# A change to a kernel

A Trainium2 kernel in raw Bass. Each change is traced through the code before it is run; then its result is given, and at the end why.

## The inputs

From the reference program:

~~~python
kernel_name = 'mk_recurrent_d1_jaxref_r4_6bab86'
~~~

The reference program's inputs, by name, type and shape:

~~~text
L0_attn_x: float32 [2, 2048, 256]
L0_attn_in_proj_w: float32 [1024, 256]
L0_attn_conv_w: float32 [512, 4]
L0_attn_conv_b: float32 [512]
L0_attn_x_proj_w: float32 [48, 512]
L0_attn_dt_proj_w: float32 [512, 16]
L0_attn_dt_proj_b: float32 [512]
L0_attn_A_log: float32 [512, 16]
L0_attn_D: float32 [512]
L0_attn_out_proj_w: float32 [256, 512]
L0_attn_mlp_w1: float32 [1024, 256]
L0_attn_mlp_w2: float32 [256, 1024]
L0_ffn_gate_w: float32 [256, 8]
L0_ffn_gate_b: float32 [8]
L0_ffn_w1: float32 [8, 256, 1024]
L0_ffn_b1: float32 [8, 1024]
L0_ffn_w2: float32 [8, 1024, 256]
L0_ffn_b2: float32 [8, 256]
~~~

## The kernel

This version passes the check below. Parts that the changes do not touch are left out, as marked.

~~~python
from contextlib import ExitStack
import concourse.bass as bass
from concourse import mybir
F32 = mybir.dt.float32
I32 = mybir.dt.int32
ALU = mybir.AluOpType
ACT = mybir.ActivationFunctionType
AX_X = mybir.AxisListType.X
P = 128
BATCH, SEQ, DM = 2, 2048, 256
DI = 2 * DM
NS = 16
RK = 16
XD = RK + 2 * NS
TAPS = 4
NE, HID = 8, 1024
BT = 512
NB = BATCH * SEQ // BT
NT = BT // P
AT = NB * NT
KC = DM // P
DC = DI // P
HC = HID // P
SLOTS = 256
TILES = (2 * BATCH * SEQ + NE * (SLOTS - 1)) // SLOTS
ZTILES = TILES + 1
# ... lines 27 to 34 left out
P_XPROJ = P_GATE + KC * NE
P_END = P_XPROJ + DC * XD
W1_COLS = KC * HID + HC
# ... lines 38 to 44 stand in the diff
           "DT0": 42, "DT1": 44, "DT2": 46, "DT3": 48, "SPE": 49, "SPL": 50, "DTA0": 51, "DTU0": 51,
           "DTA1": 54, "DTU1": 54}
STEPS_C = {"YE0": 38, "YE1": 38, "LOADN": 60, "Z0": 41, "Z1": 45,
# ... lines 48 to 66 stand in the diff
def events():
    out = [[] for _ in range(NK + 2 * BASE_STEP + 200)]
    for k in range(NK):
        out[k].append(("S", "STEP", k))
    for g in range(NB):
        out[1 + R_STEP * g] += [("R", "TX%d0" % g, None), ("R", "TX%d1" % g, None)]
        out[1 + R_STEP * g + R_STEP].append(("R", "LG%d" % g, None))
    for i in range(8):
        out[R_AT + i + (i > 3)].append(("R", "RO%d" % i, None))
# ... lines 76 to 83 stand in the diff
        for name, at in STEPS_A.items():
# ... lines 85 to 91 stand in the diff
    out[M_FROM].append(("M", "START", None))
    spent = 0
    for k in range(M_FROM, M_TO):
# ... lines 95 to 99 left out
    return [(k, *e) for k, slot in enumerate(out) for e in sorted(slot, key=lambda e: rank[e[0]])]
EVENTS = events()
def program(engine):
# ... lines 103 to 109 stand in the diff
        table[key] = (bank, count[bank])
        count[bank] += 1
    for kind, name, i in PROLOGUE + program("pe"):
# ... lines 113 to 119 stand in the diff
            take(key, 1 if name[3] == "0" else 3)
        elif key == ("R", "LG0", None):
            take(("R", "LG", None), 2)
        elif kind == "R" and name == "BL":
            take(key, 3)
        elif kind == "M" and name == "START":
# ... lines 126 to 131 stand in the diff
USES = bank_uses()
def mamba_moe(nc, x, params, weights, w_dt, moe1, moe2, moe_b2, gate_b, mlp, out, bc_rows, xn_rows, s_rows,
              slot_x, slot_y):
    with ExitStack() as ctx:
        def sb(name, shape, dtype=F32):
            return ctx.enter_context(nc.sbuf_tensor(name, shape, dtype))
        def sem(name):
            return ctx.enter_context(nc.semaphore(name))
# ... lines 140 to 142 left out
        w_out = wts[:, KC * 2 * DI:].rearrange("p (k n) -> p k n", k=DC)
        wdt = sb("wdt", [RK, DI])
        wm = sb("wm", [P, KC * HID + HC * DM])
# ... lines 146 to 164 stand in the diff
        xb = sb("xb", [P, NT, DM])
        xc = sb("xc", [P, 2, DC, BT])
        dt = sb("dt", [P, 2, DC, BT])
        dtu = sb("dtu", [P, 2, DC, BT])
        xdT = sb("xdT", [XD, BT])
        th = sb("th", [P, 2, BT])
        halo = sb("halo", [P, 2, DC, TAPS - 1])
        carry = sb("carry", [P, 2, NS * DC])
# ... lines 173 to 179 stand in the diff
        ms = sb("ms", [P, AT])
        cms = sb("cms", [P, NT])
        croot = sb("croot", [P, NT])
        eps = sb("eps", [P, 1])
        slots = sb("slots", [P, 2, AT], I32)
        gates = sb("gates", [P, 2, AT])
        eid = sb("eid", [P, ZTILES], I32)
        cmp, tie = wm[:, 0:AT * NE * NE], wm[:, AT * NE * NE:2 * AT * NE * NE]
        xs_flat = xs[:, :, :, :].rearrange("p b r d -> p (b r d)")
        ys_flat = ys[:, :, :, :].rearrange("p b r d -> p (b r d)")
        xsT_flat = xsT[:, :, :].rearrange("p k t -> p (k t)")
        xnT = (th, ys_flat.rearrange("p (k t) -> p k t", k=KC))
        AE = AT * NE
        lg, prob, rank, sel = (xs_flat[:, i * AE:(i + 1) * AE] for i in range(4))
# ... lines 194 to 202 left out
        ends = x1_flat[:, ENDS:ENDS + NE]
        base_ = x1_flat[:, BASE:BASE + NE]
        steps = x1_flat[:, STEPS:STEPS + 16]
# ... lines 206 to 215 stand in the diff
        params_in = sem("params_in")
        wm_in = sem("wm_in")
        consts = sem("consts")
        full_ = [sem("full%d" % i) for i in range(4)]
        free_ = [sem("free%d" % i) for i in range(4)]
        x_in = [sem("x_in%d" % g) for g in range(NB)]
# ... lines 222 to 227 left out
        zero_out = sem("zero_out")
        router = sem("router")
        router_exp = sem("router_exp")
        routed = sem("routed")
        scattered = sem("scattered")
        xa_in = sem("xa_in")
# ... lines 234 to 239 left out
        b_out = sem("b_out")
# ... lines 241 to 245 left out
        cb_in = [sem("cb_in%d" % i) for i in range(4)]
        decay_ready = sem("decay_ready")
        dbu_ready = sem("dbu_ready")
        scanned = sem("scanned")
        hc_ready = sem("hc_ready")
        carried = sem("carried")
        summed = sem("summed")
        y_acc = sem("y_acc")
        y_free = sem("y_free")
# ... lines 255 to 262 left out
        s_out = sem("s_out")
        w1_in = sem("w1_in")
        w2_in = sem("w2_in")
        xs_in = [sem("xs_in0"), sem("xs_in1")]
# ... lines 267 to 277 stand in the diff
        xn_t = xn_rows.rearrange("(m p t) d -> m p (t d)", p=P, t=NT)
        s_t = s_rows.rearrange("(m p t) d -> m p (t d)", p=P, t=NT)
        slot_x_t = slot_x.rearrange("(i p r) d -> i p (r d)", p=P, r=2)
# ... lines 281 to 285 left out
        def flat3(ap):
            return ap.rearrange("p t d -> p (t d)")
        def bank(key):
            return prod[:, USES[key][0], :]
        def full(eng, key):
            b, u = USES[key]
            eng.wait_ge(full_[b], u + 1)
        def free(eng, key):
            b, u = USES[key]
            if u:
                eng.wait_ge(free_[b], u)
        def read_out(eng, key):
            b, u = USES[key]
            eng.wait_ge(free_[b], u + 1)
        def is_full(key):
# ... lines 301 to 307 stand in the diff
            return xn_all[:, g * NT:(g + 1) * NT, :]
        def unit(v):
            return v // (2 * NS), v // NS % 2, v % NS
# ... lines 311 to 326 stand in the diff
                for norm in L_AFTER.get(name, ()):
                    do("L", norm, None)
            do("S", "FIRST", None)
# ... lines 330 to 333 left out
        def _(sp):
            sp.dma_start(x_dst(0), x_t[0, 0]).then_inc(x_in[0], 16)
# ... lines 336 to 339 left out
            for g in range(1, NB):
                sp.dma_start(x_dst(g), x_t[g // 2, g % 2]).then_inc(x_in[g], 16)
            def load_first(i):
                e = sp.value_load(eid[0:1, i:i + 1], min_val=0, max_val=NE - 1)
                sp.dma_start(w1[:, :], moe1[bass.ds(e, 1)].rearrange("a p n -> p (a n)")).then_inc(w1_in, 16)
            def load_second(i):
# ... lines 346 to 352 stand in the diff
                n, h, s = unit(v)
                if h == 0 and s == 0:
                    sp.wait_ge(b_out, n * 16 + 16)
                if v >= 4:
                    sp.wait_ge(dbu_ready, v - 3)
                sp.dma_start(bb[:, v % 4, :], bc_rows[n * 2 * NS + s, :].partition_broadcast(P)).then_inc(bb_in[v % 4], 16)
            def load_c(v):
                n, h, s = unit(v)
                if h == 0 and s == 0:
                    sp.wait_ge(b_out, n * 16 + 16)
                if v >= 4:
# ... lines 364 to 375 stand in the diff
                        load_c(i // 2 + 2)
                elif kind == "L" and name == "XN":
                    for g in range(NB):
                        sp.wait_ge(xn_ready, g * NT + NT)
                        sp.dma_start(xn_t[g], flat3(xn_all[:, g * NT:(g + 1) * NT, :])).then_inc(xn_out, 16)
                elif kind == "R" and name == "RO7":
                    sp.wait_ge(routed, 2)
                    sp.dma_start(wm[:, :], mlp).then_inc(wm_in, 16)
                elif kind == "A" and name == "LOADX" and i >= 1:
# ... lines 385 to 414 stand in the diff
                        load_first(0)
                        load_rows(0)
# ... lines 417 to 421 left out
                    elif name == "NEXT" and i < TILES - 1:
                        full(sp, ("M", "DN1", i))
                        load_second(i + 1)
# ... lines 425 to 431 stand in the diff
        @block.gpsimd
        def _(pool):
            def iota(dst, pattern, cm=0):
                nc.gpsimd.iota(dst, pattern, base=0, channel_multiplier=cm,
                               allow_small_or_imprecise_dtypes=True).then_inc(consts, 1)
            nc.gpsimd.memset(ident[:, :], 0.0).then_inc(consts, 1)
            nc.gpsimd.memset(below[:, :], 0.0).then_inc(consts, 1)
            nc.gpsimd.memset(earlier, 0.0).then_inc(consts, 1)
            nc.gpsimd.memset(seg, 1.0).then_inc(consts, 1)
# ... lines 441 to 443 left out
            nc.gpsimd.affine_select(out=below[:, :], in_=below[:, :], compare_op=ALU.is_ge, fill=1.0,
                                    base=0, pattern=[[-1, P]], channel_multiplier=1).then_inc(consts, 1)
            e3 = earlier.rearrange("p (e f) -> p e f", e=NE)
            nc.gpsimd.affine_select(out=e3, in_=e3, compare_op=ALU.is_ge, fill=1.0,
                                    base=0, pattern=[[-1, NE], [1, NE]], channel_multiplier=0).then_inc(consts, 1)
            nc.gpsimd.memset(seg.rearrange("p (e t) -> p e t", e=NE)[:, :, 0:1], 0.0).then_inc(consts, 1)
            nc.gpsimd.memset(ones[:, :], 1.0).then_inc(consts, 1)
            nc.gpsimd.memset(zeros, 0.0).then_inc(consts, 1)
            iota(steps, [[SLOTS, 16]])
# ... lines 453 to 464 stand in the diff
                        out=slot_x, out_offset=bass.IndirectOffsetOnAxis(ap=slots[:, k, j:j + 1], axis=0),
                        in_=xn_all[:, j, :], in_offset=None).then_inc(scattered, 16)
            def form(v):
                n, h, s = unit(v)
                if s == 0:
                    pool.wait_ge(dtu_ready, 2 * n + h + 1)
                pool.wait_ge(bb_in[v % 4], 16 * (v // 4) + 16)
                if v >= 3:
                    pool.wait_ge(scanned, 2 * (v - 3) + 2)
                b = bb[:, v % 4, :].rearrange("p (a t) -> p a t", a=1).broadcast_to([P, 2, BT])
# ... lines 475 to 489 stand in the diff
                    pool.wait_ge(ln_done, 2 * i + q + 1)
                    nc.gpsimd.tensor_tensor(dt[:, p, 2 * q:2 * q + 2, :], dt[:, p, 2 * q:2 * q + 2, :],
                                            dtu[:, p, 2 * q:2 * q + 2, :], ALU.add).then_inc(dt_ready, 1)
                elif kind == "A" and name[:3] == "DTU":
                    p, q = i % 2, int(name[3])
                    pool.wait_ge(dt_ready, 2 * i + q + 1)
                    read_out(pool, (kind, "IN2", i))
# ... lines 497 to 519 stand in the diff
        @block.scalar
        def _(act):
            act.wait_ge(stats, NORM_STEPS)
            nc.scalar.activation(roots[:, :, 0:NT], roots[:, :, 0:NT], ACT.Sqrt).then_inc(ln_root, 1)
# ... lines 524 to 526 left out
            nc.scalar.mul(neg_a, neg_a, -1.0).then_inc(neg_a_ready, 1)
# ... lines 528 to 541 left out
            def do(kind, name, i):
# ... lines 543 to 547 left out
                elif kind == "A":
                    p = i % 2
                    key = (kind, name, i)
                    if name == "XR":
                        if i == 0:
                            act.wait_ge(ln_root, 1)
                            act.wait_ge(xn_ready, NT)
                        else:
# ... lines 556 to 563 stand in the diff
                        if k == 0 and i >= 2:
                            full(act, ("C", "Z3", i - 2))
                        full(act, key)
                        nc.scalar.copy(xrT[:, p, k, :], bank(key)).then_inc(*is_free(key))
                    elif name == "HALO":
                        if i >= 1:
                            act.wait_ge(conv, i * DC * (TAPS - 1))
                        else:
                            act.wait_ge(consts, CONSTS)
# ... lines 573 to 624 left out
                elif kind == "C":
# ... lines 626 to 637 left out
                    elif name == "NORM":
                        act.wait_ge(c_inv, i + 1)
                        for t in range(NT):
                            last = nc.scalar.mul(xb[:, t, :], x1[:, t, :], croot[:, t:t + 1])
# ... lines 642 to 645 left out
                    elif name[:2] == "M1":
                        full(act, key)
                        nc.scalar.activation(th[:, USES[key][0], :], bank(key), ACT.Tanh, scale=0.5).then_inc(m_tanh, 1)
                elif kind == "L" and name == "ROOT":
                    act.wait_ge(stats, 2 * NORM_STEPS + 2 * (NB - 2))
                    nc.scalar.activation(roots[:, :, NT:], roots[:, :, NT:], ACT.Sqrt).then_inc(ln_root, 1)
                elif kind == "R" and name[:2] == "TX":
                    g, k = int(name[2]), int(name[3])
                    key = (kind, name, None)
                    full(act, key)
                    nc.scalar.copy(xnT[g % 2][:, k, :], bank(key)).then_inc(*is_free(key))
# ... lines 657 to 671 stand in the diff
                            key = ("M", "START", r)
                            full(act, key)
                            nc.scalar.copy(xsT[:, :, r:SLOTS:2], bank(key)[:, 0:KC * P].rearrange("p (k t) -> p k t", k=KC)
                                           ).then_inc(*is_free(key))
                        return
                    key = (kind, name, i)
                    if name[:2] == "UP":
                        pair = int(name[2])
                        full(act, key)
                        for j in range(2):
                            hc = 2 * pair + j
                            last = nc.scalar.activation(hid[:, 0, hc, :], bank(key)[:, j * SLOTS:(j + 1) * SLOTS],
# ... lines 684 to 703 left out
        def _(pe):
            pe.wait_ge(params_in, 64)
            pe.wait_ge(consts, CONSTS)
            def products(dst, lhs, rhs, n):
                for k in range(n):
                    last = pe.matmul(dst, lhs(k), rhs(k), start=(k == 0), stop=(k == n - 1))
                return last
            def transposes(dst, pieces):
                for j, src in enumerate(pieces):
                    last = pe.transpose(dst[:, j * P:j * P + P], src, ident[:, :])
                return last
            def do(kind, name, i):
                key = (kind, name, i)
                if kind == "A" and key in USES:
                    p = i % 2
                    dst = bank(key)
                    if name[:2] == "TR":
                        k = int(name[2])
# ... lines 722 to 728 stand in the diff
                            read_out(pe, (kind, "TR0", i))
                            read_out(pe, (kind, "TR1", i))
                        free(pe, key)
                        last = products(dst, lambda k: w_in[:, k, c * P:c * P + P], lambda k: xrT[:, p, k, :], KC)
                    elif name[:2] == "XD":
# ... lines 734 to 738 left out
                        last = products(dst[0:XD, 0:256], lambda c: par[:, P_XPROJ + c * XD:P_XPROJ + c * XD + XD],
                                        lambda c: xc[:, p, c, q * 256:q * 256 + 256], DC)
                    else:
                        c = int(name[2])
                        if c == 0:
                            read_out(pe, (kind, "XD0", i))
                            read_out(pe, (kind, "XD1", i))
# ... lines 746 to 765 stand in the diff
                    pe.wait_ge(xn_ready, g * NT + NT)
                    free(pe, key)
                    transposes(bank(key), [xn_all[:, g * NT + j, k * P:k * P + P] for j in range(NT)]).then_inc(*is_full(key))
                elif kind == "R" and name[:2] == "LG":
# ... lines 770 to 773 left out
                    for t in range(g * NT, g * NT + NT):
                        j = t - g * NT
                        last = products(bank(key)[:, t * NE:t * NE + NE], lambda k: xnT[g % 2][:, k, j * P:j * P + P],
# ... lines 777 to 831 left out
                elif kind == "M" and key in USES:
                    dst = bank(key)
                    if name[:2] == "UP":
# ... lines 835 to 843 left out
                        for r in range(2):
                            hc = 2 * pair + r
                            last = products(dst[:, r * SLOTS:(r + 1) * SLOTS], lambda k: w1v[:, k, hc * P:hc * P + P],
                                            lambda k: xsT[:, k, :], KC)
                    elif name == "MT":
                        pe.wait_ge(xs_in[(i + 1) % 2], 16 * ((i + 1) // 2) + 16)
                        free(pe, key)
                        last = transposes(dst, [xs[:, (i + 1) % 2, r, k * P:k * P + P] for k in range(KC) for r in range(2)])
                    else:
                        r = int(name[2])
# ... lines 854 to 864 stand in the diff
        def _(dve):
            count = [0]
# ... lines 867 to 870 left out
            def token_stats(g):
                dve.wait_ge(x_in[g], 16)
                for t in range(NT):
                    last = nc.vector.bn_stats(st[:, g * NT + t, :], xn_all[:, g * NT + t, :])
                norm_step(last)
                for t in range(NT):
                    last = nc.vector.bn_aggr(mv[:, g * NT + t, :], st[:, g * NT + t, :])
# ... lines 878 to 896 left out
            def step(ins):
                done[0] += 1
                ins.then_inc(router, 1)
                dve.wait_ge(router, done[0])
# ... lines 901 to 915 left out
            def route(piece):
# ... lines 917 to 967 left out
                elif piece == 7:
                    step(nc.vector.tensor_tensor(ecmp.rearrange("p (t e) -> p t e", e=NE), over_e(ti, ZTILES),
# ... lines 970 to 975 stand in the diff
            def do(kind, name, i):
                if kind == "L":
# ... lines 978 to 986 left out
                elif kind == "S" and name == "STEP":
# ... lines 988 to 990 left out
                    if s == 0 and c == 0 and h == 0 and n >= 2:
                        dve.wait_ge(carried, (n - 1) * BASE_STEP)
                    dve.wait_ge(decay_ready, k + 1)
                    dve.wait_ge(dbu_ready, v + 1)
# ... lines 995 to 1005 stand in the diff
                    if name[:2] == "CV":
                        c = int(name[2])
# ... lines 1008 to 1011 left out
                        for k in range(TAPS - 1):
# ... lines 1013 to 1015 left out
                            nc.vector.scalar_tensor_tensor(out=acc, in0=xpad[:, c, k:k + BT], scalar=w, in1=acc,
                                                           op0=ALU.mult, op1=ALU.add).then_inc(conv, 1)
                    elif name[:2] == "SL":
                        c = int(name[2])
# ... lines 1020 to 1025 stand in the diff
                elif kind == "C":
                    p = i % 2
# ... lines 1028 to 1034 stand in the diff
                    elif name[0] == "Z":
                        c = int(name[1])
                        dve.wait_ge(z_tanh, i * DC + c + 1)
                        nc.vector.scalar_tensor_tensor(out=bank(key), in0=th[:, USES[key][0], :], scalar=1.0,
                                                       in1=bank(key), op0=ALU.add, op1=ALU.mult).then_inc(z_silu, 1)
                        dve.wait_ge(z_silu, i * DC + c + 1)
                        dve.wait_ge(y_free, i * DC + c + 1)
# ... lines 1042 to 1054 left out
                    elif name[:2] == "M1":
                        q, pair = int(name[2]), int(name[3])
                        if q == 0 and pair == 0:
                            dve.wait_ge(scattered, 16 * 2 * AT)
                        dve.wait_ge(m_tanh, i * HC + q * (HC // 2) + pair + 1)
# ... lines 1060 to 1062 left out
                        ).then_inc(*is_free(key))
                    elif name[:2] == "M2":
                        q, r = int(name[2]), int(name[3])
                        full(dve, key)
# ... lines 1067 to 1086 stand in the diff
    from concourse.bass_utils import run_bass_kernel_spmd
    def a(name):
        return np.asarray(inputs[name])
    def rows(m):
# ... lines 1091 to 1112 left out
        return nc.dram_tensor(name, shape, F32, kind="Internal").ap()
# ... lines 1114 to 1118 left out
~~~

## The check

Each version is built for the chip and then run in the instruction-level simulator with its race detector on. The run must end, and the outputs must be finite and agree with the reference within bounds. A version can fail by a data race, a semaphore race, a deadlock, NaN or inf, wrong values, a read of memory that it has not written, or a refusal by the build. The simulator fills memory that was never written with NaN and refuses most reads of bytes that still belong to an earlier tile.

## Change 1, to the kernel above

~~~diff
--- before.py
+++ after.py
@@ -38,7 +38,8 @@
 NK = NB * NS * DC
 NV = NK // 2
 BASE_STEP = NS * DC
-ADDS = [n > 0 for n in range(NB)]
+GROUPS = [((1,) * NS,) * 2] + [((4,) * 4,) * 2] * (NB - 2) + [((4,) * 4, (2,) * 8)]
+HX = 6
 STEPS_A = {"LOADX": 0, "XR": 7, "TR0": 9, "TR1": 11, "HALO": 11, "IN0": 13, "CV0": 15, "TH0": 16, "SL0": 17,
            "IN1": 19, "CV1": 21, "TH1": 22, "SL1": 23, "IN2": 25, "CV2": 27, "TH2": 28, "SL2": 29,
            "IN3": 31, "CV3": 33, "TH3": 34, "SL3": 35, "HKEEP": 35, "XD0": 37, "XD1": 39, "BOUT": 40,
@@ -48,19 +49,50 @@
            "YE2": 70, "YE3": 70, "Z2": 71, "Z3": 74, "OUT0": 77, "OUT1": 79, "RMS": 81, "RCP": 82, "NORM": 82,
            "T10": 84, "T11": 86, "M100": 88, "M101": 90, "M102": 92, "M103": 94, "M200": 97, "M201": 99,
            "M110": 102, "M111": 104, "M112": 106, "M113": 108, "M210": 111, "M211": 113, "STORE": 115}
-L_AFTER = {"XR": ("L1", "L2"), "IN3": ("L3",), "CV0": ("L4",), "CV1": ("L5",), "CV2": ("L6",), "CV3": ("L7",),
-           "HKEEP": ("ROOT",), "DTU1": ("XN",)}
+L_AFTER = {"XR": ("L1", "L2", "L3", "L4"), "SL3": ("L5", "L6", "L7"), "HKEEP": ("ROOT",), "DTU1": ("XN",)}
+FIRST_A = ["LOADX", "XR", "TR0", "TR1", "HALO", "IN0", "IN1", "IN2", "IN3", "CV0", "TH0", "CV1", "TH1", "SL0", "CV2", "TH2",
+           "SL1", "CV3", "TH3", "SL2", "SL3", "HKEEP", "XD0", "XD1", "BOUT", "DT0", "DT1", "DT2", "DT3", "SPE", "SPL",
+           "DTA0", "DTU0", "DTA1", "DTU1"]
 R_STEP, R_AT = 1, 10
 M_WORK = ["UP0", "UP1", "UP2", "UP3", "MT", "DN0", "DN1", "NEXT"]
-M_FROM, M_TO = 56, NK
-D_FROM, D_STEP = NK + 12, 6
+M_FROM, M_TO = 52, NK - 38
+D_STEPS = [{"GA": M_TO + 2 + 8 * g, "MX": M_TO + 11 + 8 * g} for g in range(5)] + [
+    {"GA": NK + 2, "MX": NK + 16}, {"GA": NK + 10, "MX": NK + 36}, {"GA": NK + 16, "MX": NK + 48, "FI": NK + 52}]
 COST = {"UP": 4, "MT": 1, "DN": 9, "TR": 1, "IN": 4, "XD": 4, "DT": 2, "Z": 4, "OU": 8, "T1": 1,
         "M1": 4, "M2": 8}
 LATER = {"act": {"R": 1, "M": 1, "C": 1, "A": 1}, "dve": {"M": 1, "C": 1, "A": 0}, "pool": {"Y": 1, "A": 1},
          "pe": {"Y": 4}, "sp": {"M": 2}}
+def y_units():
+    units, q = [], 0
+    for n in range(NB):
+        for sizes in GROUPS[n]:
+            for size in sizes:
+                units += [(q, j, size) for j in range(size)]
+                q += 1
+    return units
+Y_UNIT = y_units()
+Y_GROUPS = Y_UNIT[-1][0] + 1
+LAST_UNIT = {q: v for v, (q, j, size) in enumerate(Y_UNIT)}
+FIRST_UNIT = {q: v for v, (q, j, size) in enumerate(Y_UNIT) if j == 0}
+def adds_before(v):
+    return sum(1 for u in range(v) if Y_UNIT[u][1])
+def y_buffers():
+    free, table, back = [(-1, i, None) for i in range(HX)], [], []
+    for v, (q, j, size) in enumerate(Y_UNIT):
+        free += [e for e in back if e[0] <= 2 * v + 99]
+        back = []
+        free.sort(key=lambda e: e[0])
+        at, buf, what = free.pop(0)
+        table.append((buf, what))
+        if j:
+            back.append((2 * v + 4, buf, ("summed", adds_before(v) + 1)))
+        if j == size - 1:
+            back.append((2 * v + 6, table[FIRST_UNIT[q]][0], ("y_acc", q + 1)))
+    return table
+HX_OF = y_buffers()
 def cost(kind, name):
     if kind == "Y":
-        return 4
+        return 4 if name == "ACC" else 0
     if kind not in "MAC" or name[:3] in ("DTA", "DTU"):
         return 0
     return COST.get(name[:2], COST.get(name[:1], 0))
@@ -76,8 +108,11 @@
     out[R_AT + 4].append(("R", "BL", None))
     for t in range(AT):
         out[R_AT + 9 + t].append(("R", "SC%d" % t, None))
-    for w in range(NV // 2):
-        out[4 * w + 3].append(("Y", "SUM", w))
+    for v in range(NV):
+        if Y_UNIT[v][1]:
+            out[2 * v + 1].append(("Y", "ADD", v))
+        if Y_UNIT[v][1] == Y_UNIT[v][2] - 1:
+            out[2 * v + 1].append(("Y", "ACC", Y_UNIT[v][0]))
     for n in range(NB):
         for name, at in STEPS_C.items():
             out[n * BASE_STEP + at].append(("C", name, n))
@@ -85,7 +120,13 @@
             if n + 1 < NB:
                 out[n * BASE_STEP + at].append(("A", name, n + 1))
     for g in range(NB):
-        out[D_FROM + D_STEP * g if g < NB - 1 else NK + BASE_STEP].append(("D", None, g))
+        at = D_STEPS[g]
+        out[at["GA"]] += [("D", "LD", g), ("D", "GA", g)]
+        out[at["MX"] - 4].append(("D", "GT", g))
+        out[at["MX"]] += [("D", "MX0", g), ("D", "MX1", g)]
+        fi = at.get("FI", at["MX"] + 1)
+        out[fi] += [("D", "FI0", g), ("D", "FI1", g)]
+        out[fi + 1].append(("D", "ST", g))
     work = [(w, t) for t in range(TILES) for w in M_WORK]
     other = [sum(cost(kind, name) for kind, name, i in slot) for slot in out]
     total = sum(cost("M", w) for w, t in work) + sum(other[M_FROM:M_TO])
@@ -103,7 +144,7 @@
     later = LATER.get(engine, {})
     return [e for k, q, e in sorted((k + later.get(kind, 0), q, (kind, name, i))
                                     for q, (k, kind, name, i) in enumerate(EVENTS))]
-PROLOGUE = [("A", name, 0) for name in STEPS_A]
+PROLOGUE = [("A", name, 0) for name in FIRST_A]
 def bank_uses():
     count, table, toggle = [0] * 4, {}, 0
     def take(key, bank):
@@ -113,7 +154,7 @@
         key = (kind, name, i)
         first = kind == "A" and i == 0
         if kind == "A" and name[:2] in ("TR", "IN", "XD", "DT") and name[:3] not in ("DTA", "DTU"):
-            take(key, int(name[2]) % 2 if first else 0)
+            take(key, int(name[2]) if first else 0)
         elif kind == "C" and name[:2] in ("Z0", "Z1", "Z2", "Z3", "OU", "T1", "M1", "M2"):
             take(key, int(name[-1]) % 2 if i == NB - 1 and name not in ("Z0", "Z1") else 1)
         elif kind == "R" and name[:2] == "TX":
@@ -126,6 +167,9 @@
             take(("M", "START", 0), 2)
             take(("M", "START", 1), 3)
         elif kind == "M" and name != "NEXT" and key != ("M", "MT", TILES - 1):
+            take(key, 2 + toggle)
+            toggle = 1 - toggle
+        elif kind == "D" and name in ("GT", "MX0", "MX1"):
             take(key, 2 + toggle)
             toggle = 1 - toggle
     return table
@@ -146,19 +190,17 @@
         wm1 = wm[:, 0:KC * HID].rearrange("p (k n) -> p k n", k=KC)
         wm2 = wm[:, KC * HID:].rearrange("p (k n) -> p k n", k=HC)
         ident = sb("ident", [P, P])
-        ones = sb("ones", [P, P])
-        below = sb("below", [P, P])
+        gmat = sb("gmat", [P, AT * NE])
+        ones, below = gmat[:, 0:P], gmat[:, P:2 * P]
         late = sb("late", [P, 2 * HC * SLOTS + W1_COLS + HC * DM])
         hid = late[:, 0:2 * HC * SLOTS].rearrange("p (b k t) -> p b k t", b=2, k=HC)
         w1 = late[:, 2 * HC * SLOTS:2 * HC * SLOTS + W1_COLS]
         w2 = late[:, 2 * HC * SLOTS + W1_COLS:].rearrange("p (k n) -> p k n", k=HC)
         xn_all = late[:, 0:AT * DM].rearrange("p (t d) -> p t d", t=AT)
         w1v = w1[:, 0:KC * HID].rearrange("p (k n) -> p k n", k=KC)
-        b2pad = sb("b2pad", [P, DM])
         xs = sb("xs", [P, 2, 2, DM])
         xsT = sb("xsT", [P, KC, SLOTS])
         ys = sb("ys", [P, 2, 2, DM])
-        xa = sb("xa", [P, NT, DM])
         x1 = sb("x1", [P, NT, DM])
         xrT = sb("xrT", [P, 2, KC, BT])
         xpad = sb("xpad", [P, DC, TAPS - 1 + BT])
@@ -173,7 +215,7 @@
         bb = sb("bb", [P, 4, BT])
         cb = sb("cb", [P, 4, BT])
         dbu = sb("dbu", [P, 3, 2, BT])
-        hxc = sb("hxc", [P, 4, 2, BT])
+        hxc = sb("hxc", [P, HX, 2, BT])
         st = sb("st", [P, AT, 6])
         mv = sb("mv", [P, AT, 2])
         roots = sb("roots", [P, 2, AT])
@@ -206,10 +248,15 @@
         ti = x1_flat[:, TI:TI + ZTILES]
         ef = x1_flat[:, EF:EF + ZTILES]
         ecmp = x1_flat[:, 384:384 + ZTILES * NE]
-        zeros = xb[:, :, :].rearrange("p t d -> p (t d)")
+        zeros = xc[:, 1, 0:2, :].rearrange("p c t -> p (c t)")
         ZROWS = NT * P
-        gy = dt[:, :, :, :].rearrange("p b c t -> p (b c t)").rearrange("p (b k t d) -> p b k t d", b=2, k=2, t=NT)
-        sx = dtu[:, :, :, :].rearrange("p b c t -> p (b c t)").rearrange("p (b k t d) -> p b k t d", b=2, k=2, t=NT)
+        gy = [w.rearrange("p (k t d) -> p k t d", k=2, t=NT) for w in
+              (w1[:, 0:KC * HID], late[:, 2 * HC * SLOTS + W1_COLS:])]
+        sx = [w.rearrange("p (k t d) -> p k t d", k=2, t=NT) for w in
+              (late[:, 0:HC * SLOTS], dtu[:, 0, :, :].rearrange("p c t -> p (c t)"))]
+        diag = [w.rearrange("p (k t m) -> p k t m", k=2, t=NT) for w in (xs_flat, ys_flat)]
+        gate_t = xdT[0:NE, :]
+        b2 = xsT[0:NE, 0, :]
         state = ctx.enter_context(nc.psum_tensor("state", [P, 2, BT], F32))
         ysum = ctx.enter_context(nc.psum_tensor("ysum", [P, 2, BT], F32))
         prod = ctx.enter_context(nc.psum_tensor("prod", [P, 4, BT], F32))
@@ -267,11 +314,10 @@
         ys_out = [sem("ys_out0"), sem("ys_out1")]
         gathered = [sem("gathered0"), sem("gathered1")]
         sx_in = [sem("sx_in0"), sem("sx_in1")]
-        d_scaled = sem("d_scaled")
-        d_mixed = sem("d_mixed")
+        b2_in = sem("b2_in")
+        d_diag = sem("d_diag")
         d_gate = sem("d_gate")
         d_prod = sem("d_prod")
-        d_ready = sem("d_ready")
         stored = [sem("stored0"), sem("stored1")]
         x_t = x.rearrange("(b h t p) d -> h b p t d", b=BATCH, t=NT, p=P)
         out_t = out.rearrange("(b h t p) d -> h b p t d", b=BATCH, t=NT, p=P)
@@ -301,7 +347,7 @@
             return full_[USES[key][0]], 1
         def is_free(key):
             return free_[USES[key][0]], 1
-        CONSTS = 16
+        CONSTS = 15
         NORM_STEPS = 7
         neg_a = par[:, P_ALOG:P_ALOG + NS * DC]
         def x_dst(g):
@@ -311,16 +357,6 @@
         def col(k):
             n, h, s = unit(k // 2)
             return s * DC + 2 * h + k % 2
-        def store(sp, g):
-            sp.wait_ge(d_ready, g + 1)
-            sp.dma_start(out_t[g // 2, g % 2], sx[:, g % 2, 0]).then_inc(stored[g % 2], 16)
-        def finish(dve, g):
-            b = g % 2
-            dve.wait_ge(d_gate, g + 1)
-            dve.wait_ge(sx_in[b], 32 * (g // 2 + 1))
-            nc.vector.tensor_tensor(sx[:, b, 0], sx[:, b, 0], gy[:, b, 0], ALU.mult).then_inc(d_prod, 1)
-            dve.wait_ge(d_prod, g + 1)
-            nc.vector.tensor_tensor(sx[:, b, 0], sx[:, b, 0], sx[:, b, 1], ALU.add).then_inc(d_ready, 1)
         def walk(engine, do):
             for kind, name, i in PROLOGUE:
                 do(kind, name, i)
@@ -346,7 +382,6 @@
                 e = sp.value_load(eid[0:1, i:i + 1], min_val=0, max_val=NE - 1)
                 sp.dma_start(w2[:, :, :].rearrange("p k n -> p (k n)"),
                              moe2[bass.ds(e, 1)].rearrange("a p n -> p (a n)")).then_inc(w2_in, 16)
-                sp.dma_start(b2pad[0:1, :], moe_b2[bass.ds(e, 1)]).then_inc(w2_in, 16)
             def load_rows(i):
                 sp.dma_start(xs[:, i % 2, :, :].rearrange("p r d -> p (r d)"), slot_x_t[i]).then_inc(xs_in[i % 2], 16)
             def load_b(v):
@@ -364,12 +399,13 @@
                     sp.wait_ge(hc_ready, 2 * (v - 3))
                 sp.dma_start(cb[:, v % 4, :], bc_rows[n * 2 * NS + NS + s, :].partition_broadcast(P)).then_inc(cb_in[v % 4], 16)
             def do(kind, name, i):
-                if kind == "S" and name == "FIRST":
+                key = (kind, name, i)
+                if key == ("A", "BOUT", 0):
                     for v in range(3):
                         load_b(v)
                     for v in range(2):
                         load_c(v)
-                elif kind == "S" and i % 2 == 0:
+                elif kind == "S" and name == "STEP" and i % 2 == 0:
                     if i // 2 + 3 < NV:
                         load_b(i // 2 + 3)
                     if i // 2 + 2 < NV:
@@ -385,30 +421,36 @@
                     if i == 1:
                         sp.wait_ge(xn_out, 16 * NB)
                     full(sp, ("A", "TR1", i - 1))
-                    sp.dma_start(flat3(xa[:, :, :]), xn_t[i]).then_inc(xa_in, 16)
+                    if i >= 3:
+                        full(sp, ("C", "T11", i - 3))
+                    sp.dma_start(flat3(xb[:, :, :]), xn_t[i]).then_inc(xa_in, 16)
                 elif kind == "C" and name == "LOADN":
                     if i == 0:
                         sp.wait_ge(routed, 2)
                     else:
                         sp.wait_ge(s_out, i * 16)
                     sp.dma_start(flat3(x1[:, :, :]), xn_t[i]).then_inc(x1_in, 16)
-                elif kind == "C" and name == "STORE":
+                elif kind == "C" and name == "STORE" and i < NB - 1:
                     read_out(sp, ("C", "M210", i))
                     read_out(sp, ("C", "M211", i))
                     sp.dma_start(s_t[i], flat3(x1[:, :, :])).then_inc(s_out, 16)
-                elif kind == "D":
-                    g = i
-                    if g == 0:
-                        sp.wait_ge(scanned, NK)
-                        sp.wait_ge(s_out, 16 * (NB - 1))
-                    if g == NB - 1:
-                        sp.wait_ge(s_out, 16 * NB)
-                    if g >= 2:
-                        sp.wait_ge(stored[g % 2], 16 * (g // 2))
-                    sp.dma_start(flat3(sx[:, g % 2, 0]), s_t[g]).then_inc(sx_in[g % 2], 16)
-                    sp.dma_start(sx[:, g % 2, 1], x_t[g // 2, g % 2]).then_inc(sx_in[g % 2], 16)
-                    if g >= 1:
-                        store(sp, g - 1)
+                elif kind == "D" and name == "LD":
+                    if i == 0:
+                        for b in range(2):
+                            sp.wait_ge(ys_out[b], 16 * ((TILES + 1 - b) // 2))
+                        sp.dma_start(b2, moe_b2).then_inc(b2_in, 16)
+                    if i == 1:
+                        sp.wait_ge(dbu_ready, (NB - 1) * 2 * NS)
+                    if i >= 2:
+                        sp.wait_ge(stored[i % 2], 16 * (i // 2))
+                    sp.dma_start(sx[i % 2][:, 1], x_t[i // 2, i % 2]).then_inc(sx_in[i % 2], 16)
+                    if i < NB - 1:
+                        sp.wait_ge(s_out, 16 * (i + 1))
+                        sp.dma_start(flat3(sx[i % 2][:, 0]), s_t[i]).then_inc(sx_in[i % 2], 16)
+                elif kind == "D" and name == "ST":
+                    read_out(sp, (kind, "MX0", i))
+                    read_out(sp, (kind, "MX1", i))
+                    sp.dma_start(out_t[i // 2, i % 2], sx[i % 2][:, 0]).then_inc(stored[i % 2], 16)
                 elif kind == "M":
                     if name == "START":
                         sp.wait_ge(scattered, 16 * 2 * AT)
@@ -425,7 +467,6 @@
                         if i < TILES - 2:
                             load_rows(i + 2)
             walk("sp", do)
-            store(sp, NB - 1)
             for b in range(2):
                 sp.wait_ge(stored[b], 16 * NB // 2)
                 sp.wait_ge(ys_out[b], 16 * ((TILES + 1 - b) // 2))
@@ -453,12 +494,8 @@
             iota(ti, [[1, ZTILES]])
             nc.gpsimd.memset(halo[:, :, :, :], 0.0).then_inc(consts, 1)
             nc.gpsimd.memset(carry[:, :, :], 0.0).then_inc(consts, 1)
-            nc.gpsimd.memset(b2pad[:, :], 0.0).then_inc(consts, 1)
             nc.gpsimd.memset(eps[:, :], RMS_EPS).then_inc(consts, 1)
             pool.wait_ge(consts, CONSTS)
-            for i in range(ZTILES * SLOTS // ZROWS):
-                pool.dma_start(slot_x[i * ZROWS:(i + 1) * ZROWS, :].rearrange("(p t) d -> p (t d)", p=P),
-                               zeros).then_inc(zero_out, 16)
             def scatter(j):
                 for k in range(2):
                     pool.indirect_dma_start(
@@ -475,15 +512,19 @@
                 nc.gpsimd.tensor_tensor(dbu[:, v % 3, :, :], dtu[:, n % 2, 2 * h:2 * h + 2, :], b,
                                         ALU.mult).then_inc(dbu_ready, 1)
             def do(kind, name, i):
-                if kind == "S" and name == "FIRST":
-                    form(0)
-                    form(1)
-                elif kind == "S" and i % 2 == 0 and i // 2 + 2 < NV:
+                if kind == "S" and name == "STEP" and i % 2 == 0 and i // 2 + 2 < NV:
                     form(i // 2 + 2)
-                elif kind == "Y" and ADDS[i // NS]:
-                    pool.wait_ge(hc_ready, 4 * i + 4)
-                    a = 2 * (i % 2)
-                    nc.gpsimd.tensor_tensor(hxc[:, a, :, :], hxc[:, a, :, :], hxc[:, a + 1, :, :],
+                elif kind == "A" and name == "HKEEP" and i == 0:
+                    pool.wait_ge(x_in[NB - 1], 16)
+                    for z in range(ZTILES * SLOTS // ZROWS):
+                        pool.dma_start(slot_x[z * ZROWS:(z + 1) * ZROWS, :].rearrange("(p t) d -> p (t d)", p=P),
+                                       zeros).then_inc(zero_out, 16)
+                elif kind == "Y" and name == "ADD":
+                    to, piece = HX_OF[FIRST_UNIT[Y_UNIT[i][0]]][0], HX_OF[i][0]
+                    pool.wait_ge(hc_ready, 2 * i + 2)
+                    if Y_UNIT[i][1] > 1:
+                        pool.wait_ge(summed, adds_before(i))
+                    nc.gpsimd.tensor_tensor(hxc[:, to, :, :], hxc[:, to, :, :], hxc[:, piece, :, :],
                                             ALU.add).then_inc(summed, 1)
                 elif kind == "A" and name[:3] == "DTA":
                     p, q = i % 2, int(name[3])
@@ -497,23 +538,25 @@
                     read_out(pool, (kind, "IN3", i))
                     nc.gpsimd.tensor_tensor(dtu[:, p, 2 * q:2 * q + 2, :], dt[:, p, 2 * q:2 * q + 2, :],
                                             xc[:, p, 2 * q:2 * q + 2, :], ALU.mult).then_inc(dtu_ready, 1)
+                    if i == 0 and q == 0:
+                        form(0)
+                        form(1)
                 elif kind == "R" and name[:2] == "SC":
                     if name == "SC0":
                         pool.wait_ge(routed, 2)
                         pool.wait_ge(zero_out, 16 * (ZTILES * SLOTS // ZROWS))
                     scatter(int(name[2:]))
-                elif kind == "D":
+                elif kind == "D" and name == "GA":
                     g = i
                     if g == 0:
-                        pool.wait_ge(scanned, NK)
                         for b in range(2):
                             pool.wait_ge(ys_out[b], 16 * ((TILES + 1 - b) // 2))
                     if g >= 2:
-                        pool.wait_ge(d_prod, g - 1)
+                        full(pool, (kind, "MX1", g - 2))
                     for t in range(NT):
                         for k in range(2):
                             pool.indirect_dma_start(
-                                out=gy[:, g % 2, k, t, :], out_offset=None, in_=slot_y,
+                                out=gy[g % 2][:, k, t, :], out_offset=None, in_=slot_y,
                                 in_offset=bass.IndirectOffsetOnAxis(ap=slots[:, k, g * NT + t:g * NT + t + 1], axis=0)
                             ).then_inc(gathered[g % 2], 16)
             walk("pool", do)
@@ -556,8 +599,8 @@
                             act.wait_ge(ln_root, 2)
                             act.wait_ge(xa_in, i * 16)
                         for t in range(NT):
-                            rows = xn_all[:, t, :] if i == 0 else xa[:, t, :]
-                            last = nc.scalar.mul(xa[:, t, :], rows, roots[:, 1, i * NT + t:i * NT + t + 1])
+                            rows = xn_all[:, t, :] if i == 0 else xb[:, t, :]
+                            last = nc.scalar.mul(xb[:, t, :], rows, roots[:, 1, i * NT + t:i * NT + t + 1])
                         last.then_inc(xr_ready, 1)
                     elif name[:2] == "TR":
                         k = int(name[2])
@@ -657,15 +700,30 @@
                 elif kind == "R" and name == "RO0":
                     act.wait_ge(router, 3)
                     nc.scalar.activation(lg, lg, ACT.Exp).then_inc(router_exp, 1)
-                elif kind == "D":
+                elif kind == "D" and name == "GA":
                     g = i
-                    act.wait_ge(gathered[g % 2], 16 * 2 * NT * (g // 2 + 1))
-                    for t in range(NT):
-                        j = g * NT + t
-                        last = nc.scalar.mul(gy[:, g % 2, 0, t, :], gy[:, g % 2, 0, t, :], gates[:, 0, j:j + 1])
-                    last.then_inc(d_scaled, 1)
-                    act.wait_ge(d_mixed, g + 1)
-                    nc.scalar.activation(gy[:, g % 2, 0], gy[:, g % 2, 0], ACT.Silu).then_inc(d_gate, 1)
+                    if g == 0:
+                        for b in range(2):
+                            act.wait_ge(ys_out[b], 16 * ((TILES + 1 - b) // 2))
+                    if g >= 2:
+                        full(act, (kind, "MX1", g - 2))
+                    for k in range(2):
+                        for t in range(NT):
+                            j = g * NT + t
+                            last = nc.scalar.mul(diag[g % 2][:, k, t, :], ident[:, :], gates[:, k, j:j + 1])
+                    last.then_inc(d_diag, 1)
+                elif kind == "D" and name == "GT":
+                    key = (kind, name, i)
+                    if i == 0:
+                        act.wait_ge(b_out, 16 * NB)
+                    else:
+                        full(act, (kind, "MX1", i - 1))
+                    full(act, key)
+                    nc.scalar.copy(gate_t, bank(key)[0:NE, :]).then_inc(*is_free(key))
+                elif kind == "D" and name[:2] == "MX":
+                    key = (kind, name, i)
+                    full(act, key)
+                    nc.scalar.activation(bank(key), bank(key), ACT.Silu).then_inc(d_gate, 1)
                 elif kind == "M":
                     if name == "START":
                         for r in range(2):
@@ -722,7 +780,7 @@
                         if k == 0:
                             pe.wait_ge(xr_ready, i + 1)
                         free(pe, key)
-                        last = transposes(dst, [xa[:, j, k * P:k * P + P] for j in range(NT)])
+                        last = transposes(dst, [xb[:, j, k * P:k * P + P] for j in range(NT)])
                     elif name[:2] == "IN":
                         c = int(name[2])
                         if c == 0:
@@ -746,20 +804,18 @@
                         free(pe, key)
                         last = pe.matmul(dst, wdt[:, c * P:c * P + P], xdT[0:RK, :], start=True, stop=True)
                     last.then_inc(*is_full(key))
-                elif kind == "Y":
-                    n, h, pair = i // NS, i // 8 % 2, i % 8
-                    if pair == 0 and i:
-                        pe.wait_ge(y_free, 2 * (2 * n + h))
-                    if ADDS[n]:
-                        pe.wait_ge(summed, sum(ADDS[:n]) * NS + i % NS + 1)
-                        pieces = [2 * (i % 2)]
+                elif kind == "Y" and name == "ACC":
+                    v = LAST_UNIT[i]
+                    first = FIRST_UNIT[i] % NS == 0
+                    if first and v >= NS:
+                        pe.wait_ge(y_free, 2 * (v // NS))
+                    if Y_UNIT[v][1]:
+                        pe.wait_ge(summed, adds_before(v) + 1)
                     else:
-                        pe.wait_ge(hc_ready, 4 * i + 4)
-                        pieces = [2 * (i % 2), 2 * (i % 2) + 1]
+                        pe.wait_ge(hc_ready, 2 * v + 2)
                     for c in range(2):
-                        for a in pieces:
-                            last = pe.matmul(ysum[:, c, :], ident[:, :], hxc[:, a, c, :], start=(pair == 0 and a == pieces[0]),
-                                             stop=(pair == 7 and a == pieces[-1]))
+                        last = pe.matmul(ysum[:, c, :], ident[:, :], hxc[:, HX_OF[FIRST_UNIT[i]][0], c, :], start=first,
+                                         stop=v % NS == NS - 1)
                     last.then_inc(y_acc, 1)
                 elif kind == "R" and name[:2] == "TX":
                     g, k = int(name[2]), int(name[3])
@@ -854,11 +910,33 @@
                         if r == 0:
                             read_out(pe, ("M", "UP2", i))
                             read_out(pe, ("M", "UP3", i))
-                            pe.wait_ge(w2_in, i * 32 + 32)
+                            pe.wait_ge(w2_in, i * 16 + 16)
                         free(pe, key)
-                        for k in range(HC):
-                            pe.matmul(dst[:, 0:DM], hid[:, 0, k, r:SLOTS:2], w2[:, k, :], start=(k == 0), stop=False)
-                        last = pe.matmul(dst[:, 0:DM], ones[:, :], b2pad[:, :], start=False, stop=True)
+                        last = products(dst[:, 0:DM], lambda k: hid[:, 0, k, r:SLOTS:2], lambda k: w2[:, k, :], HC)
+                    last.then_inc(*is_full(key))
+                elif kind == "D" and name == "GT":
+                    if i == 0:
+                        pe.wait_ge(routed, 2)
+                    free(pe, key)
+                    for t in range(NT):
+                        j = i * NT + t
+                        last = pe.matmul(bank(key)[0:NE, t * P:t * P + P], gmat[:, j * NE:j * NE + NE], ident[:, :],
+                                         start=True, stop=True)
+                    last.then_inc(*is_full(key))
+                elif kind == "D" and name[:2] == "MX":
+                    b = i % 2
+                    if name == "MX0":
+                        pe.wait_ge(gathered[b], 16 * 2 * NT * (i // 2 + 1))
+                        pe.wait_ge(d_diag, i + 1)
+                        pe.wait_ge(b2_in, 16)
+                        read_out(pe, (kind, "GT", i))
+                    free(pe, key)
+                    for r in range(2):
+                        t = 2 * int(name[2]) + r
+                        dst = bank(key)[:, r * DM:r * DM + DM]
+                        for k in range(2):
+                            pe.matmul(dst, diag[b][:, k, t, :], gy[b][:, k, t, :], start=(k == 0), stop=False)
+                        last = pe.matmul(dst, gate_t[:, t * P:t * P + P], b2, start=False, stop=True)
                     last.then_inc(*is_full(key))
             walk("pe", do)
         @block.vector
@@ -970,6 +1048,7 @@
                                                  over_t(ends, ZTILES), ALU.is_ge))
                     step(nc.vector.tensor_reduce(ef, ecmp.rearrange("p (t e) -> p t e", e=NE), AX_X, ALU.add))
                     step(nc.vector.tensor_scalar(ef, ef, float(NE - 1), None, ALU.min))
+                    step(nc.vector.tensor_tensor(gmat[:, :], sel, prob, ALU.mult))
                     nc.vector.tensor_copy(eid[:, :], ef).then_inc(routed, 1)
                     dve.wait_ge(routed, 1)
                     dve.sem_inc(routed, 1)
@@ -995,11 +1074,15 @@
                     nc.vector.tensor_tensor_scan(state[:, c, :], state[:, c, :], dbu[:, v % 3, c, :],
                                                  carry[:, n % 2, col(k):col(k) + 1], ALU.mult, ALU.add
                                                  ).then_inc(scanned, 1)
-                    dve.wait_ge(cb_in[v % 4], 16 * (v // 4) + 16)
-                    if v >= 4:
-                        dve.wait_ge(y_acc, v // 2 - 1)
+                    buf, what = HX_OF[v]
+                    if c == 0:
+                        dve.wait_ge(cb_in[v % 4], 16 * (v // 4) + 16)
+                        if what and what[0] == "summed":
+                            dve.wait_ge(summed, what[1])
+                        elif what:
+                            dve.wait_ge(y_acc, what[1])
                     dve.wait_ge(scanned, k + 1)
-                    nc.vector.tensor_tensor(hxc[:, v % 4, c, :], state[:, c, :], cb[:, v % 4, :],
+                    nc.vector.tensor_tensor(hxc[:, buf, c, :], state[:, c, :], cb[:, v % 4, :],
                                             ALU.mult).then_inc(hc_ready, 1)
                 elif kind == "A":
                     p = i % 2
@@ -1020,6 +1103,8 @@
                         key = (kind, "IN%d" % c, i)
                         if c == 0 and i >= 2:
                             full(dve, ("C", "OUT1", i - 2))
+                        if c == 0 and i == 1:
+                            dve.wait_ge(zero_out, 16 * (ZTILES * SLOTS // ZROWS))
                         dve.wait_ge(tanh_c, i * DC + c + 1)
                         nc.vector.scalar_tensor_tensor(out=xc[:, p, c, :], in0=dtu[:, p, c, :], scalar=1.0,
                                                        in1=bank(key), op0=ALU.add, op1=ALU.mult).then_inc(*is_free(key))
@@ -1028,7 +1113,7 @@
                     key = (kind, name, i)
                     if name[:2] == "YE":
                         c = int(name[2])
-                        dve.wait_ge(y_acc, 8 * (2 * i + c // 2) + 8)
+                        dve.wait_ge(y_acc, Y_UNIT[(2 * i + c // 2) * NS + NS - 1][0] + 1)
                         nc.vector.scalar_tensor_tensor(out=xc[:, p, c, :], in0=xc[:, p, c, :],
                                                        scalar=par[:, P_D + c:P_D + c + 1], in1=ysum[:, c % 2, :],
                                                        op0=ALU.mult, op1=ALU.add).then_inc(y_free, 1)
@@ -1067,20 +1152,22 @@
                         nc.vector.scalar_tensor_tensor(out=x1[:, 2 * q + r, :], in0=bank(key)[:, 0:DM], scalar=0.5,
                                                        in1=x1[:, 2 * q + r, :], op0=ALU.mult, op1=ALU.add
                                                        ).then_inc(*is_free(key))
-                elif kind == "D":
-                    g = i
-                    b = g % 2
-                    dve.wait_ge(d_scaled, g + 1)
-                    for t in range(NT):
-                        j = g * NT + t
-                        last = nc.vector.scalar_tensor_tensor(out=gy[:, b, 0, t, :], in0=gy[:, b, 1, t, :],
-                                                              scalar=gates[:, 1, j:j + 1], in1=gy[:, b, 0, t, :],
-                                                              op0=ALU.mult, op1=ALU.add)
-                    last.then_inc(d_mixed, 1)
-                    if g >= 1:
-                        finish(dve, g - 1)
+                elif kind == "D" and name[:2] == "FI":
+                    b, q = i % 2, int(name[2])
+                    key = (kind, "MX%d" % q, i)
+                    pieces = bank(key).rearrange("p (t d) -> p t d", t=2)
+                    last = i == NB - 1
+                    s_rows_ = x1[:, 2 * q:2 * q + 2, :] if last else sx[b][:, 0, 2 * q:2 * q + 2, :]
+                    dve.wait_ge(d_gate, 2 * i + q + 1)
+                    if q == 0:
+                        dve.wait_ge(sx_in[b], 16 * (2 * (i // 2 + 1) - last))
+                    if last:
+                        read_out(dve, ("C", "M2%d1" % q, i))
+                    nc.vector.tensor_tensor(pieces, pieces, s_rows_, ALU.mult).then_inc(d_prod, 1)
+                    dve.wait_ge(d_prod, 2 * i + q + 1)
+                    nc.vector.tensor_tensor(sx[b][:, 0, 2 * q:2 * q + 2, :], pieces, sx[b][:, 1, 2 * q:2 * q + 2, :],
+                                            ALU.add).then_inc(*is_free(key))
             walk("dve", do)
-            finish(dve, NB - 1)
 def kernel(**inputs):
     import numpy as np
     import concourse.bacc as bacc
~~~

### Trace

1. Hunks in order.
- Constants: `ADDS` becomes `GROUPS`/`HX=6`; new `FIRST_A`, `M_TO=NK-38`, `D_STEPS`, and the tables `Y_UNIT` and `HX_OF`.
- Events: Y splits into ADD/ACC, and D into LD, GA, GT, MX, FI, ST.
- `bank_uses`: the first batch spreads over banks 0-3; D alternates between banks 2 and 3.
- SBUF: `gmat` holds `ones`/`below`; `b2pad` and `xa` go; `hxc` grows to 6; the views `zeros`, `gy` and `sx` move to other memory; `diag`, `gate_t` and `b2` are new views.
- Semaphores: `b2_in`, `d_diag` in; `d_scaled`, `d_mixed`, `d_ready` out; `CONSTS` 15.
- sp: first loads at BOUT, XR rows into `xb`, new LD and ST.
- pool: zero DMAs at HKEEP, ADD, gathers. act: diagonals, gate copy, Silu. PE: ACC, GT, MX. DVE: `gmat`, the `hxc` waits, FI.

2. Constants. NK = 8*16*4 = 512, BASE_STEP = 64, M_TO = 474, NV = 256. GROUPS has 1+6+1 = 8 entries of 32 units each, so `Y_UNIT` has 256. TILES = 10232//256 = 39, ZTILES = 40, giving 20 zero DMAs. One consts memset (`b2pad`) is gone: 16-1 = 15 agrees.

3. SBUF space: `hxc` adds 8 KiB; `xa` gives back 4 KiB and `b2pad` 1 KiB; `gmat` equals `ones`+`below`. Net +3 KiB. The total cannot be formed, because allocations are left out.

4. Does `hxc` get overwritten early? For size 1, v=6 takes the buffer of v=0 with `("y_acc", 1)`. For size 4, from an empty start, v=0..3 take A,B,C,D; pieces B,C,D return on `summed` and head A on `y_acc`. v=4..7 take E,F,B,C; v=8 takes D, v=9 takes A. DVE waits at `c == 0` before either half is written. `summed` is numbered by `adds_before(v)+1` and `y_acc` by group, both in issue order. Closed by `dve.wait_ge(y_acc, what[1])` and its `summed` twin.

5. Can ACC and YE block each other? At v=16 PE sits at slot 33+4 = 37 waiting `y_free >= 2`; DVE reaches YE0/YE1 at slot 39, having run units to v=19, whose buffer needs only v=13. YE0 waits for `Y_UNIT[15][0]+1 = 16`, met at PE slot 35. No cycle. `start=first` falls once per bank per half, at the half's first group.

6. Pool: ADD v waits `hc_ready >= 2v+2`, and for j>1 also the previous `summed`, which the Trainium skill's GPSIMD reference page would ask only across cores. `form(0)` after DTU0 needs `dtu_ready >= 1` and `bb_in`, loaded by sp at BOUT. Who issues the BOUT DMA is in omitted lines; every printed sp branch lacks one, so sp does not swallow its own.

7. `zeros` is 1024 columns of `xc[:,1]`. The first later write there is SL0 of batch 1, held by the new `zero_out` wait of 320. `xb` as row buffer: LOADX 3 waits T11 of batch 0; NORM of i-2 at act slot about (i-1)*64+19 follows act's `full` on TR1 of i. Both close.

8. Tail views. `gy` is 2048 columns of w1 and w2, `sx[0]` is `hid` half 0, `diag` is xs and ys; pool, sp and act wait `ys_out` totals first. `sx[1]` is `dtu[:,0]`, last read by units up to 223; sp waits `dbu_ready >= 7*32 = 224`. `gate_t` overwrites xdT after `b_out` 128 and after PE's GT, which follows the last DT. `b2` covers 8 partitions and is waited by `b2_in`.

9. Matmul shapes. GT: lhsT [128,8], rhs `ident`, out [8,128] per t, each closed at once. MX: two diagonal products and a K=8 bias product per 256-column half; the first half is complete before the second's start clears bits, which the Trainium skill's PSUM page permits since only bits are cleared. Whether `sel*prob` equals the gates depends on omitted route lines.

10. Tail order on sp. LATER["sp"] shifts only M, so D events keep their slots. LD g sits at `at["GA"]`; ST g at `fi + 1`, with `fi = MX + 1` unless "FI" is given.
- g=0..4: LD at 476+8g, MX at 485+8g, ST at 487+8g.
- g=5: LD 514, MX 528, ST 530.
- g=6: LD 522, MX 548, ST 550.
- g=7: LD 528, MX 560, FI 564, ST 565.

11. LD for i>=2 does `sp.wait_ge(stored[i % 2], 16 * (i // 2))`. Is the store it needs always issued earlier on sp?
- LD 2 (slot 492) needs `stored[0] >= 16`: ST 0 at 487, yes.
- LD 3 (500) needs ST 1 at 495, yes.
- LD 4 (508) needs ST 2 at 503, yes.
- LD 5 (514) needs `stored[1] >= 32`: ST 1, ST 3 at 511, yes.
- LD 6 (522) needs `stored[0] >= 48`: ST 4 at 519, yes.
- LD 7 (528) needs `stored[1] >= 48`: ST 1, ST 3 and ST 5. ST 5 is at 530, behind LD 7 in the same stream.

12. Can anything else raise `stored[1]`? Its only increment is `sp.dma_start(out_t[...], ...).then_inc(stored[i % 2], 16)` in the ST branch, executed by sp itself. At LD 7 at most 32 has been posted. Could same-slot ordering help? The slots differ by two, and `program` sorts by slot first. Sp therefore stops at LD 7 for ever: ST 5, 6, 7 are never issued.

13. Other engines at that point: act and pool GA 7 at slot 528 wait on `full` of MX1 5, appended earlier in that slot, so they pass. DVE FI0 7 waits `sx_in[1] >= 16*(8-1) = 112`, of which 96 arrives; it stalls behind sp too.

14. Earlier failures? FI waits `d_gate`, then `sx_in`; its output releases the bank, and ST reads after both banks' release. The gate copy waits the previous MX1. FI 7's `x1` read is held by `read_out` on M2q1. No race closes against the code before slot 528.

15. Forecast: the hang is certain on every schedule, since one in-order stream waits on a store placed after the wait. The unseen SBUF total (+3 KiB) and the gate product are only possible faults. The version should fail by deadlock, sp blocked at LD 7 on `stored[1] >= 48` with 32 posted.

Verdict before the run: it deadlocks (chance of passing: 4 in 100).

### Result

The version deadlocked.

~~~text
DeadlockException: Deadlock detected!
simulate(): machine quiescent with 5 timeline(s) still parked — deadlock:
  Core 0: SP waits for an instruction of its own.
  Core 0: SP is stuck at I-2425 (DMACopy, kernel.py:446): stored1 (Sem182) is 32 and must be >= 48. SP I-2428 (DMACopy, kernel.py:453) would add 16, but comes 2 instructions after this wait, on the same engine; 1 more instruction would add to it.
  Core 0: PL is stuck at I-16012 (EventSemaphore, just after kernel.py:558): barrier_Pool_Activation_PE_DVE_SP_gather (Sem96) is 2 and must be >= 4. SP I-16009 (Drain) would add 1, but comes 10 instructions after I-2425, where SP is stuck; 1 more instruction would add to it.
  Core 0: ACT is stuck at I-16004 (EventSemaphore, just after kernel.py:726): barrier_Pool_Activation_PE_DVE_SP_release (Sem97) is 0 and must be >= 1. PL I-16013 (EventSemaphore) would add 4, but comes 1 instruction after I-16012, where PL is stuck.
  Core 0: PE is stuck at I-16006 (EventSemaphore, just after kernel.py:767): barrier_Pool_Activation_PE_DVE_SP_release (Sem97) is 0 and must be >= 1. PL I-16013 (EventSemaphore) would add 4, but comes 1 instruction after I-16012, where PL is stuck.
  Core 0: DVE is stuck at I-15989 (EventSemaphore, just before kernel.py:1166): sx_in1 (Sem176) is 96 and must be >= 112. SP I-2425 (DMACopy, kernel.py:446) would add 16, but SP is stuck at it.
~~~

## Trying a fix

Steps 11 and 12 found this fault: SP's stuck DMACopy I-2425 is LD 7, `stored1` is 32 where 48 is required, and I-2428 is ST 5. LD 7 must follow ST 5's slot `NK + 18`, so its "GA" becomes `NK + 19`; waits stay unchanged.

~~~diff
--- before.py
+++ after.py
@@ -58,5 +58,5 @@
 M_FROM, M_TO = 52, NK - 38
 D_STEPS = [{"GA": M_TO + 2 + 8 * g, "MX": M_TO + 11 + 8 * g} for g in range(5)] + [
-    {"GA": NK + 2, "MX": NK + 16}, {"GA": NK + 10, "MX": NK + 36}, {"GA": NK + 16, "MX": NK + 48, "FI": NK + 52}]
+    {"GA": NK + 2, "MX": NK + 16}, {"GA": NK + 10, "MX": NK + 36}, {"GA": NK + 19, "MX": NK + 48, "FI": NK + 52}]
 COST = {"UP": 4, "MT": 1, "DN": 9, "TR": 1, "IN": 4, "XD": 4, "DT": 2, "Z": 4, "OU": 8, "T1": 1,
         "M1": 4, "M2": 8}
~~~

ST 5 at slot 530 now precedes LD 7 at 531, so SP can post the third store before waiting for 48. LD 7 then supplies the missing 16 of `sx_in1`. GA 7 still follows MX 5 at 528 and precedes GT 7 at 556; bank order, semaphore counts and memory totals stay the same. A wrong value or a race in the tail that the hang hid is the remaining risk, and it looks small. Chance of passing: 88 in 100.

The patched version passed the check.

The pass confirms the reorder: `ST` 5 at 530 now precedes `LD` 7 at 531, every wait kept. It is a cure in the code; the patched version was not run on a chip. "must follow ST 5's slot" is too strict: `NK + 18` would also serve, since g = 5 appends its events first. The entry also moves `GA` 7 three slots on; a separate `LD` slot would spare that.

## Why change 1 failed

SP issues its events in slot order, so a wait there cannot be met by an increment that only a later SP event issues. Before the change, the `D` event of g - 1 stored g - 2, ahead of the wait in event g. A chip would hang too: the code leaves the wait unsatisfiable, which the Trainium skill's "Debugging Trainium Hangs" page names as a cause of hangs. Not run.

The trace in hindsight. Steps 10 to 12 decided it, and they hold; step 13's 96 against 112 on DVE appears in the message too.

Step 6 rested on left-out lines for who issues the `BOUT` DMA. Steps 3 and 9 left the SBUF total and the gate product open, for the same reason. The patched version passed with only the "GA" entry of g = 7 changed, so none of these three fails the check. That pass also bears out, for the simulator, step 14's claim that no race comes earlier, which that step argued only briefly.

To carry over. When a change places the events of an in-order engine by a slot table, list for each wait its place beside that of every increment which it needs and which the same engine issues; that increment must come earlier in the stream, and within one slot the order of the events decides. Include the last, irregular entries, where here `LD` 7 came two slots before `ST` 5.
